# A change to a kernel

A Trainium2 kernel in raw Bass. Each change is traced through the code before it is run; then its result is given, and at the end why.

## The inputs

From the reference program:

~~~python
kernel_name = 'mk_xattn_ffn_d2_seqx_r8_a6c5c4'
~~~

The reference program's inputs, by name, type and shape:

~~~text
x: float32 [4, 256, 256]
ctx_2048: float32 [4, 256, 256]
itok_BxS_0_1023: int32 [4, 256]
mask_BxSxS2_ff0: float32 [4, 256, 256]
L0_xattn_wq: float32 [256, 256]
L0_xattn_bq: float32 [256]
L0_xattn_wk: float32 [256, 256]
L0_xattn_bk: float32 [256]
L0_xattn_wv: float32 [256, 256]
L0_xattn_bv: float32 [256]
L0_xattn_wo: float32 [256, 256]
L0_xattn_bo: float32 [256]
L0_ffn_Wg: float32 [8, 256, 256]
L0_ffn_Wu: float32 [8, 256, 256]
L0_ffn_Wd: float32 [8, 256, 256]
L0_ffn_Wr: float32 [256, 8]
L0_ffn_temperature: float32 [1]
L1_xattn_W_kvc: float32 [256, 64]
L1_xattn_W_dq: float32 [256, 96]
L1_xattn_W_uq: float32 [96, 2048]
L1_xattn_W_qr: float32 [96, 1024]
L1_xattn_W_uk: float32 [64, 2048]
L1_xattn_W_kr: float32 [64, 64]
L1_xattn_W_uv: float32 [64, 2048]
L1_xattn_W_o: float32 [2048, 256]
L1_ffn_ln1_w: float32 [256]
L1_ffn_ln2_w: float32 [256]
L1_ffn_Wq: float32 [256, 4096]
L1_ffn_Wk: float32 [256, 512]
L1_ffn_Wv: float32 [256, 512]
L1_ffn_Wo: float32 [4096, 256]
L1_ffn_Wr: float32 [256, 32]
L1_ffn_expert_bias: float32 [32]
L1_ffn_Wg: float32 [32, 256, 128]
L1_ffn_Wu: float32 [32, 256, 128]
L1_ffn_Wd: float32 [32, 128, 256]
L1_ffn_Wsg: float32 [256, 128]
L1_ffn_Wsu: float32 [256, 128]
L1_ffn_Wsd: float32 [128, 256]
~~~

## The kernel

This version passes the check below. Parts that the changes do not touch are left out, as marked.

~~~python
import math
from contextlib import ExitStack
import concourse.bass as bass
from concourse import mybir
F32 = mybir.dt.float32
F32R = mybir.dt.float32r
BF16 = mybir.dt.bfloat16
I32 = mybir.dt.int32
ALU = mybir.AluOpType
ACT = mybir.ActivationFunctionType
AX_X = mybir.AxisListType.X
P = 128
B, S, D = 4, 256, 256
# ... lines 14 to 24 left out
    def sem(self, name):
        handle = self.stage_ctx.enter_context(self.nc.semaphore(name))
        self.stage_sems.append(handle)
        return handle
# ... lines 29 to 45 left out
def wait_from_one(eng, sem, value):
    if not isinstance(value, int) or value > 0:
# ... lines 48 to 53 left out
class Group:
    def __init__(self, n, outer, inner):
        self.n, self.outer, self.inner = n, outer, inner
def pipelined(eng, outer, inner, begin, step, finish):
    begin(Group(0, 0, 0))
    with eng.Fori(0, outer - 1) as o:
        with eng.Fori(0, inner - 1) as i:
            step(Group(o * inner + i, o, i), Group(o * inner + i + 1, o, i + 1), False)
        step(Group(o * inner + inner - 1, o, inner - 1), Group(o * inner + inner, o + 1, 0), True)
    last = outer - 1
    with eng.Fori(0, inner - 1) as i:
        step(Group(last * inner + i, last, i), Group(last * inner + i + 1, last, i + 1), False)
    finish(Group(outer * inner - 1, last, inner - 1))
class Norm:
    def __init__(self, env, tag, mem, rms_weight=None, dst=None):
# ... lines 69 to 113 left out
    def tensor_transpose(self, pe, banks):
        for b in range(B):
# ... lines 116 to 119 left out
            for k in range(KD):
                for t in range(2):
                    last = pe.transpose(bank[:, k, t, :], self.xn[:, 2 * b + t, k * P:(k + 1) * P], self.e.ident[:])
            last.then_inc(self.s_tr, 1)
    def scalar_hi(self, act, banks, hi):
        for b in range(B):
            act.wait_ge(self.s_tr, b + 1)
            act.activation(hi[:, :, b * S:(b + 1) * S], banks[b % 2][:].rearrange("p (k q) -> p k q", k=KD),
                           ACT.Copy).then_inc(self.s_hi, 1)
# ... lines 129 to 160 left out
def quantised_attention(env):
    nc, dram, x = env.nc, env.dram, env.x
    bank = env.bank
    with ExitStack() as mem:
        sb = lambda n, s, d=F32: env.sb(f"qa_{n}", s, d, mem)
        sem = lambda n: env.sem(f"qa_{n}")
# ... lines 167 to 180 left out
        with ExitStack() as prep:
# ... lines 182 to 210 left out
            def _(act):
                act.wait_ge(s_in, 64)
                act.activation(wkv_hi[:], wkvT[:], ACT.Copy).then_inc(s_hi, 1)
                act.activation(c_hi[:], ctxT[:], ACT.Copy).then_inc(s_hi, 1)
                act.wait_ge(s_rows, 1)
                act.activation(w_rows[:].rearrange("p w d -> p (w d)"), bank[0][:], ACT.Copy).then_inc(s_rowc, 1)
                act.wait_ge(s_wTp, 1)
                act.activation(wT[:].rearrange("p w k d -> p (w k d)"), bank[1][:].bitcast(BF16),
                               ACT.Copy).then_inc(s_wT, 1)
                for n in range(2):
                    act.wait_ge(s_xTp, n + 1)
                    act.activation(xqT[:, :, n * 512:(n + 1) * 512],
                                   bank[n][:].bitcast(BF16).rearrange("p (k q) -> p k q", k=KD), ACT.Copy).then_inc(s_xT, 1)
            @block.vector
            def _(dve):
                dve.wait_ge(s_in, 64)
                wquant.run(dve, wq_wo[:])
                for i in range(4):
                    dve.tensor_scalar(diag[:, i, :], env.ident[:], wquant.scale[:, i:i + 1], None, ALU.mult).then_inc(s_diag, 1)
# ... lines 230 to 242 left out
                dve.tensor_tensor(q_tok[:], q_tok[:], bias_rows[:, 0, :].unsqueeze(1).broadcast_to([P, NT, D]),
# ... lines 244 to 275 left out
        with ExitStack() as loop:
# ... lines 277 to 283 left out
            pT = sl("pT", [P, 2, HG0, S])
            oT = sl("oT", [P, S])
            s_zero = sem("zeros_ready")
            s_dh, s_dl, s_v = sem("parts_hi_ready"), sem("parts_lo_ready"), sem("values_ready")
            s_T, s_Ta, s_Tv = sem("qk_T_in_psum"), sem("q_and_low_keys_copied"), sem("high_keys_copied")
# ... lines 289 to 298 left out
            twice = lambda v: v.unsqueeze(2).broadcast_to([P, HG0, 2, HD0])
            def pT_view(u):
                return pT[:, :, 2 * (u // 2):2 * (u // 2) + 2, (u % 2) * P:(u % 2 + 1) * P]
# ... lines 302 to 315 left out
            def _(act):
                act.wait_ge(s_mask, 16)
                act.wait_ge(s_zero, 2)
                with act.Fori(0, B) as b:
                    with act.Fori(0, NG0) as g:
                        it = b * NG0 + g
                        for t in range(2):
                            act.activation(qd[:, t, :, 0:2, :], twice(slices(q_tok, b, g, t)), ACT.Copy).then_inc(s_dh, 1)
                            act.activation(kd[:, t, :, 0::2, :], twice(slices(kv_tok, b, g, t)), ACT.Copy).then_inc(s_dh, 1)
                        act.wait_ge(s_T, 2 * it + 1)
                        act.activation(kT[0:64, :, 0, :], bank[0][0:64, :].rearrange("p (a n) -> p a n", a=2),
                                       ACT.Copy).then_inc(s_Ta, 1)
                        act.wait_ge(s_T, 2 * it + 2)
                        act.activation(qT[:].rearrange("p a n -> p (a n)"), bank[1][:], ACT.Copy).then_inc(s_Ta, 1)
                        for u in range(4):
# ... lines 331 to 334 left out
                            if u == 2:
                                act.wait_ge(s_pT, 4 * it + 1)
                                act.activation(pT_view(0), pT_bank(0), ACT.Copy).then_inc(s_pTa, 1)
                        act.wait_ge(s_pT, 4 * it + 3)
                        act.activation(pT_view(2), pT_bank(2), ACT.Copy).then_inc(s_pTa, 1)
            @block.vector
            def _(dve):
# ... lines 342 to 344 left out
                with dve.Fori(0, B) as b:
                    with dve.Fori(0, NG0) as g:
# ... lines 347 to 353 left out
                        dve.wait_ge(s_T, 2 * it + 1)
                        dve.tensor_copy(kT[64:P, :, 1, :], bank[0][64:P, :].rearrange("p (a n) -> p a n", a=2)).then_inc(s_Tv, 1)
                        for u in range(4):
                            dve.wait_ge(s_s, 4 * it + u + 1)
                            row = mask[:].rearrange("p t n -> p (t n)")[:, bass.ds(b * 2 * S + (u % 2) * S, S)]
                            dve.scalar_tensor_tensor(prob[:, u], bank[4 + u][:].rearrange("p (j n) -> p j n", j=2), 0.25,
                                                     row.unsqueeze(1).broadcast_to([P, 2, S]),
# ... lines 361 to 374 left out
                        for t in range(2):
                            o4 = bank[2][:, t * P:(t + 1) * P].rearrange("p (a j d) -> p a j d", a=2, j=2)
                            inv = rinv[:, t::2, :].unsqueeze(3).broadcast_to([P, 2, 2, HD0])
# ... lines 378 to 381 left out
            def _(pe):
                with pe.Fori(0, B * NG0) as it:
                    for n, src in ((0, kd), (1, qd)):
                        pe.wait_ge(s_dl, 4 * it + 4)
                        for p in range(2):
                            for t in range(2):
                                last = pe.transpose(bank[n][:, p * S + t * P:p * S + (t + 1) * P],
                                                    src[:, t, 2 * p:2 * p + 2, :, :].rearrange("p h a d -> p (h a d)").bitcast(F32),
                                                    env.ident[:])
                        last.then_inc(s_T, 1)
# ... lines 392 to 397 left out
                    for u in range(4):
# ... lines 399 to 403 left out
                        for k in range(2):
                            for j in range(2):
                                last = pe.transpose(pT_bank(u)[:, k, j, :], prob[:, u, j, k * P:(k + 1) * P], env.ident[:])
                        last.then_inc(s_pT, 1)
                    pe.wait_ge(s_v, 2 * it + 2)
                    for p in range(2):
                        pe.wait_ge(s_pTa, 2 * it + p + 1)
                        pe.wait_ge(s_pTv, 2 * it + p + 1)
                        for k in range(2):
                            last = pe.matmul(bank[p][:], vp[:, k].rearrange("p h d -> p (h d)"),
                                             pT[:, k, 2 * p:2 * p + 2, :].rearrange("p h n -> p (h n)"),
# ... lines 415 to 417 left out
                    for t in range(2):
                        last = pe.transpose(bank[2][:, t * P:(t + 1) * P], oT[:, tokens(t)], env.ident[:])
                    last.then_inc(s_oT, 1)
        with ExitStack() as fin:
# ... lines 422 to 424 left out
            s_oTp, s_oT2, s_y, s_ys, s_add = (sem(n) for n in (
# ... lines 426 to 428 left out
            def _(act):
                for n in range(2):
                    act.wait_ge(s_oTp, n + 1)
                    act.activation(oqT[:, :, n * 512:(n + 1) * 512],
                                   bank[n][:].bitcast(BF16).rearrange("p (k q) -> p k q", k=KD), ACT.Copy).then_inc(s_oT2, 1)
            @block.gpsimd
            def _(pool):
                pool.tensor_tensor(x[:], x[:], bias_rows[:, 3, :].unsqueeze(1).broadcast_to([P, NT, D]),
                                   ALU.add).then_inc(s_add, 1)
            @block.vector
            def _(dve):
                oquant.run(dve, o_tok[:])
                for t in range(NT):
                    dve.wait_ge(s_y, t // 2 * 2 + 2)
# ... lines 443 to 449 left out
            def _(pe):
                pe.wait_ge(oquant.ready, 1)
                turn_rows(pe, oquant, s_oTp)
                for t in range(NT):
# ... lines 454 to 456 left out
                    last.then_inc(s_y, 1)
# ... lines 458 to 460 left out
I = 128
# ... lines 462 to 464 left out
def experts(env, tag, layer):
# ... lines 466 to 471 left out
    with ExitStack() as mem:
        sb = lambda n, s, d=F32: env.sb(f"{tag}_{n}", s, d, mem)
        sem = lambda n: env.sem(f"{tag}_{n}")
# ... lines 475 to 503 left out
        s_const, s_wr, s_stage = sem("const_loaded"), sem("wr_split"), [sem(f"stage_loaded{j}") for j in range(2)]
# ... lines 505 to 521 left out
        def _(sp):
            sp.dma_start(wr[:], dram[f"{tag}_wr"]).then_inc(s_const, 16)
            sp.dma_start(rt_bias[:], dram[f"{tag}_route"]).then_inc(s_const, 16)
            if layer:
                sp.dma_start(rms_w[:], dram["ln2_rows"]).then_inc(s_const, 16)
            else:
                sp.dma_start(before[:], dram["before"]).then_inc(s_const, 16)
            sp.dma_start(sel[:], dram["sel"]).then_inc(s_const, 16)
# ... lines 530 to 542 left out
        def _(pool):
            if layer:
                pool.wait_ge(s_const, n_const)
# ... lines 546 to 562 left out
        def _(act):
            if layer:
                norm.scalar_stats(act)
            act.wait_ge(s_const, n_const)
            act.activation(wr_hi[:], wr[:], ACT.Copy).then_inc(s_wr, 1)
            def hi_half(u, j, it, n):
# ... lines 569 to 571 left out
                act.activation(w_hi[j][:], stage[j][:], ACT.Copy).then_inc(s_hi, 1)
# ... lines 573 to 575 left out
            for c in range(NC):
                act.wait_ge(s_lg, c + 1)
                act.activation(logitT[:, c * CH:(c + 1) * CH], [WB, X7][c][0:32, :], ACT.Copy).then_inc(s_lgc, 1)
# ... lines 579 to 588 left out
            def unit(n):
# ... lines 590 to 594 left out
                act.activation(act_hi[c][:], act_f[:], ACT.Copy).then_inc(s_ahi, 1)
            run_units(act, unit, hi_half, LOOPS, UNITS)
        @block.vector
        def _(dve):
            if layer:
                dve.wait_ge(s_const, n_const)
# ... lines 601 to 610 left out
            row = lambda v, n: v.unsqueeze(2).broadcast_to([P, NT, n])
            if layer == 0:
                inh, e8 = score[:, :, 0:E], [P, NT, E, E]
                by_j = lambda v: v.unsqueeze(2).broadcast_to(e8)
                by_e = lambda v: v.unsqueeze(3).broadcast_to(e8)
                dve.wait_ge(s_const, n_const)
# ... lines 617 to 633 left out
                link(dve.tensor_tensor(pairs[:], pairs[:], before[:].unsqueeze(1).broadcast_to(e8), ALU.mult))
# ... lines 635 to 650 left out
            else:
                dve.wait_ge(s_sc, 1)
                link(dve.tensor_tensor(wrest[:, :, 0:E], score[:], rt_bias[:].unsqueeze(1).broadcast_to([P, NT, E]),
# ... lines 654 to 701 left out
        def _(pe):
# ... lines 703 to 713 left out
            for t in range(NT):
                last = pe.transpose(GATE[:, t * 32:(t + 1) * 32], logitT[:, tokens(t)], env.ident[0:32, 0:32])
# ... lines 716 to 755 left out
            with pe.Fori(0, LOOPS) as it:
                for j in range(2):
# ... lines 758 to 760 left out
                    nxt = (of(it, 1) if j == 0 else of(it + 1, 0))
                    up_part(u + 1, 0, 1 - j, 2 * u + 2, nxt)
# ... lines 763 to 789 left out
HG = 4
NG = H1 // HG
FW = KVC + RD
def latent_attention(env):
    nc, dram, x = env.nc, env.dram, env.x
    with ExitStack() as mem:
        sb = lambda n, s, d=F32: env.sb(f"la_{n}", s, d, mem)
        sem = lambda n: env.sem(f"la_{n}")
        bank = env.bank
# ... lines 799 to 810 left out
        s_val, s_qcp, s_qch, s_qcl = (sem(n) for n in ("vals_ready", "q_cT_in_psum", "q_cT_hi_ready", "q_cT_lo_ready"))
# ... lines 812 to 816 left out
        s_q, s_qc, s_rot, s_roped = sem("q_in_psum"), sem("q_copied"), sem("q_rotated"), sem("q_roped")
# ... lines 818 to 821 left out
        s_o, s_oh, s_ol = sem("oT_in_psum"), sem("oT_hi_ready"), sem("oT_lo_ready")
        s_y, s_add = sem("y_in_psum"), sem("residual_added")
        half = RD // 2
        SCALE = 1.0 / math.sqrt(HD1 + RD)
        with ExitStack() as prep:
# ... lines 827 to 853 left out
            def _(pool):
# ... lines 855 to 860 left out
                pool.wait_ge(s_val, 2)
            @block.scalar
            def _(act):
                act.wait_ge(s_in, n_in)
                act.activation(w_dq_hi[:], w_dq[:], ACT.Copy).then_inc(s_wdq, 1)
                act.activation(wa_hi[:, :, KVC:], qr[:], ACT.Copy, scale=SCALE).then_inc(s_qrh, 1)
                for c in range(2):
                    act.wait_ge(s_kvT, c + 1)
                    act.activation(kvcT[:, c * 512:(c + 1) * 512], kvT_bank[c][0:KVC, :], ACT.Copy).then_inc(s_kvTc, 1)
                for n in range(2):
                    act.wait_ge(s_key, n + 1)
                    act.activation(keys[:, 4 * n:4 * n + 4, :], bank[4 + n][:].rearrange("p (t f) -> p t f", t=4),
                                   ACT.Copy).then_inc(s_keyc, 1)
                act.wait_ge(s_keyc, 2)
                act.activation(vals[:, :, 0, :], keys[:, :, 0:KVC], ACT.Copy).then_inc(s_val, 1)
                for n in range(4):
                    act.wait_ge(s_wap, n + 1)
                    act.activation(wa_hi[:, 4 * n:4 * n + 4, 0:KVC],
                                   bank[6 + n % 2][0:QC, 0:4 * KVC].rearrange("p (h c) -> p h c", h=4),
                                   ACT.Copy, scale=SCALE).then_inc(s_wah, 1)
                for n in range(8):
                    act.wait_ge(s_cp, n + 1)
                    act.activation(c_hi[:, 2 * n:2 * n + 2, :], bank[6 + n % 2][:].rearrange("p (h d) -> p h d", h=2),
                                   ACT.Copy).then_inc(s_ch, 1)
                norm.scalar_hi(act, bank[0:2], h_hi)
                for n in range(2):
                    act.wait_ge(s_kTp, n + 1)
                    act.activation(kT_hi[:, n * 512:(n + 1) * 512], bank[4 + n][:], ACT.Copy).then_inc(s_kTh, 1)
                for c in range(2):
                    act.wait_ge(s_qcp, c + 1)
                    act.activation(qcT_hi[:, c * 512:(c + 1) * 512], bank[2 + c][0:QC, :], ACT.Copy).then_inc(s_qch, 1)
            @block.vector
            def _(dve):
# ... lines 894 to 914 left out
                for t in range(2):
                    cs = lambda v, lo, n: v[:, t, lo:lo + n].unsqueeze(1).broadcast_to([P, B, n])
                    last = dve.tensor_tensor(a4[:, :, t, :], k4[:, :, t, KVC:], cs(key_cos, 0, RD), ALU.mult)
                    dve.tensor_tensor(b4[:, :, t, 0:half], k4[:, :, t, KVC + half:], cs(key_sin, 0, half), ALU.mult)
                    last = dve.tensor_tensor(b4[:, :, t, half:], k4[:, :, t, KVC:KVC + half], cs(key_sin, half, half), ALU.mult)
                    last.then_inc(s_turn, 1)
                dve.wait_ge(s_val, 1)
                dve.tensor_tensor(vals[:, :, 1, :], keys[:, :, 0:KVC], vals[:, :, 0, :].bitcast(F32),
                                  ALU.subtract).then_inc(s_val, 1)
                dve.wait_ge(s_qrh, 1)
                dve.scalar_tensor_tensor(wa_lo[:, :, KVC:], qr[:], SCALE, wa_hi[:, :, KVC:].bitcast(F32),
                                         ALU.mult, ALU.subtract).then_inc(s_qrl, 1)
                for n in range(4):
                    dve.wait_ge(s_wah, n + 1)
                    dve.scalar_tensor_tensor(wa_lo[:, 4 * n:4 * n + 4, 0:KVC],
                                             bank[6 + n % 2][0:QC, 0:4 * KVC].rearrange("p (h c) -> p h c", h=4), SCALE,
# ... lines 931 to 947 left out
                dve.memset(credit[:, 0:1], 0.0).then_inc(s_ol, 1)
                dve.memset(credit[:, 1:2], 0.0).then_inc(s_add, 1)
            @block.tensor
            def _(pe):
# ... lines 952 to 982 left out
                for n in range(2):
                    for j in range(4):
                        last = pe.transpose(bank[4 + n][:, j * P:(j + 1) * P], keys[:, 4 * n + j, :], env.ident[:])
# ... lines 986 to 1008 left out
        oT_hi, oT_lo = sb("oT_hi", [P, HG, S], F32R), sb("oT_lo", [P, HG, S], F32R)
# ... lines 1010 to 1013 left out
        def pT_part(act, it, u):
            act.wait_ge(s_pT, 4 * it + u + 1)
            act.activation(pT_view(pT_hi, u), bank[2 + u % 2][:].rearrange("p (k j n) -> p k j n", k=2, j=2),
                           ACT.Copy).then_inc(s_pTh, 1)
        @block.gpsimd
        def _(pool):
            with pool.Fori(0, B) as b:
# ... lines 1021 to 1024 left out
                with pool.Fori(0, NG) as g:
                    it = b * NG + g
                    for t in range(2):
                        pool.wait_ge(s_rot, 6 * it + 3 * t + 3)
                        pool.tensor_tensor(q[:, t, :, KVC:], rot_a[:, t], rot_b[:, t], ALU.add).then_inc(s_roped, 1)
                    for u in range(4):
                        pool.wait_ge(s_inv, 4 * it + u + 1)
                        pool.tensor_tensor(prob[:, u], prob[:, u], rinv[:, u, :].unsqueeze(2).broadcast_to([P, 2, S]),
                                           ALU.mult).then_inc(s_prob, 1)
        @block.scalar
        def _(act):
            with act.Fori(0, B * NG) as it:
                for t in range(2):
                    act.wait_ge(s_q, 2 * it + t + 1)
                    act.activation(q[:, t], bank[t][:].rearrange("p (h f) -> p h f", h=HG), ACT.Copy).then_inc(s_qc, 1)
                for t in range(2):
                    act.wait_ge(s_qT, 2 * it + t + 1)
                    act.activation(qT_hi[:, t], bank[2 + t][:].rearrange("p (h n) -> p h n", h=HG),
                                   ACT.Copy).then_inc(s_qTh, 1)
# ... lines 1044 to 1052 left out
                for j in range(2):
                    act.wait_ge(s_o, 2 * it + j + 1)
                    act.activation(oT_hi[:, 2 * j:2 * j + 2, :], bank[j][:].rearrange("p (h n) -> p h n", h=2),
                                   ACT.Copy).then_inc(s_oh, 1)
        @block.vector
        def _(dve):
            with dve.Fori(0, B) as b:
                with dve.Fori(0, NG) as g:
                    it = b * NG + g
                    for t in range(2):
                        dve.wait_ge(s_qc, 2 * it + t + 1)
                        cs = lambda v, lo, n: v[:, t, lo:lo + n].unsqueeze(1).broadcast_to([P, HG, n])
                        dve.tensor_tensor(rot_a[:, t], q[:, t, :, KVC:], cs(key_cos, 0, RD), ALU.mult).then_inc(s_rot, 1)
                        dve.tensor_tensor(rot_b[:, t, :, 0:half], q[:, t, :, KVC + half:], cs(key_sin, 0, half),
                                          ALU.mult).then_inc(s_rot, 1)
                        dve.tensor_tensor(rot_b[:, t, :, half:], q[:, t, :, KVC:KVC + half], cs(key_sin, half, half),
                                          ALU.mult).then_inc(s_rot, 1)
# ... lines 1070 to 1089 left out
                    for j in range(2):
                        dve.wait_ge(s_oh, 2 * it + j + 1)
                        dve.tensor_tensor(oT_lo[:, 2 * j:2 * j + 2, :], bank[j][:].rearrange("p (h n) -> p h n", h=2),
                                          oT_hi[:, 2 * j:2 * j + 2, :].bitcast(F32), ALU.subtract).then_inc(s_ol, 1)
                    dve.wait_ge(s_y, it + 1)
# ... lines 1095 to 1099 left out
        def _(pe):
            with pe.Fori(0, B) as b:
                with pe.Fori(0, NG) as g:
# ... lines 1103 to 1105 left out
                    pe.wait_ge(s_ol, 2 * it + 1)
# ... lines 1107 to 1111 left out
                    for t in range(2):
                        pe.wait_ge(s_roped, 2 * it + t + 1)
                        for h in range(HG):
                            last = pe.transpose(bank[2 + t][:, h * P:(h + 1) * P], q[:, t, h, :], env.ident[:])
# ... lines 1116 to 1128 left out
                    for u in range(4):
# ... lines 1130 to 1133 left out
                        for k in range(2):
                            for j in range(2):
                                last = pe.transpose(view[:, k, j, :], prob[:, u, j, k * P:(k + 1) * P], env.ident[:])
# ... lines 1137 to 1145 left out
                    for t in range(2):
                        for h in range(HG):
                            if t == 0 and h % 2 == 0:
                                pe.wait_ge(s_ol, 2 * it + h // 2 + 2)
                            head = bass.ds(g * HG * D + h * D, D)
                            last = split3(pe, bank[4][:, t * D:(t + 1) * D], (oT_hi[:, h, tokens(t)], oT_lo[:, h, tokens(t)]),
                                          (c_hi[:].rearrange("p h d -> p (h d)")[:, head],
                                           c_lo[:].rearrange("p h d -> p (h d)")[:, head]), h == 0, h == HG - 1)
                    last.then_inc(s_y, 1)
NKV, REP, HD = 4, 8, 128
QKV = (REP + 2) * HD
NR = REP + 1
TURNS = [(), (0, 1), (2, 3), (4, 5), (6,), (7,)]
def grouped_attention(env):
    nc, dram, x = env.nc, env.dram, env.x
    SCALE = 1.0 / math.sqrt(HD)
    half = HD // 2
    bank = env.bank
    with ExitStack() as mem:
        sb = lambda n, s, d=F32: env.sb(f"ga_{n}", s, d, mem)
        sem = lambda n: env.sem(f"ga_{n}")
        h_hi, h_lo = sb("h_hi", [P, KD, TOK + S], F32R), sb("h_lo", [P, KD, TOK + S], F32R)
        with ExitStack() as prep:
            rms_w = env.sb("ga_rms_w", [P, D], F32, prep)
            layer_norm = Norm(env, "ga_ln", prep, dst=x)
            norm = Norm(env, "ga", prep, rms_w)
            s_w, s_keep = sem("norm_weight_loaded"), sem("input_kept")
            s_hi_again, s_lo_again = sem("first_batch_hi_again"), sem("first_batch_lo_again")
            block = prep.enter_context(nc.Block())
            @block.sync
            def _(sp):
                sp.dma_start(rms_w[:], dram["ln1_rows"]).then_inc(s_w, 16)
            @block.gpsimd
            def _(pool):
                pool.tensor_copy(env.x_in[:], x[:]).then_inc(s_keep, 1)
                layer_norm.gpsimd_rstd(pool)
                norm.gpsimd_rstd(pool)
            @block.scalar
            def _(act):
                act.wait_ge(layer_norm.s_xn, NT)
                norm.scalar_stats(act)
                norm.scalar_hi(act, bank[0:2], h_hi)
                act.wait_ge(norm.s_hi, 1)
                act.activation(h_hi[:, :, TOK:], h_hi[:, :, 0:S].bitcast(F32), ACT.Copy).then_inc(s_hi_again, 1)
                act.wait_ge(s_hi_again, 1)
            @block.vector
            def _(dve):
                layer_norm.vector_normalise(dve, s_keep)
                dve.wait_ge(s_w, 16)
                norm.vector_normalise(dve)
                norm.vector_lo(dve, bank[0:2], h_hi, h_lo)
                dve.wait_ge(norm.s_lo, B)
                dve.tensor_copy(h_lo[:, :, TOK:], h_lo[:, :, 0:S]).then_inc(s_lo_again, 1)
                dve.wait_ge(s_lo_again, 1)
            @block.tensor
            def _(pe):
                norm.tensor_transpose(pe, bank[0:2])
        cos, sin = sb("cos", [P, 2, HD]), sb("sin", [P, 2, HD])
        causal = sb("causal", [P, P], BF16)
        stage_w, stage_wo = sb("stage_w", [P, KD, QKV]), sb("stage_wo", [P, REP, D])
        w_hi, w_lo = sb("w_hi", [P, KD, QKV], F32R), sb("w_lo", [P, KD, QKV], F32R)
        wo_hi, wo_lo = sb("wo_hi", [P, REP, D], F32R), sb("wo_lo", [P, REP, D], F32R)
        hs_hi, hs_lo = sb("hs_hi", [P, KD, S], F32R), sb("hs_lo", [P, KD, S], F32R)
        qkv = sb("qkv", [P, 2, QKV])
        val = sb("val", [P, 2, HD])
        rot = sb("rot", [P, NR, HD])
        roped = sb("roped", [P, 2, NR, HD])
        T_hi, T_lo = sb("T_hi", [P, NR, S], F32R), sb("T_lo", [P, NR, S], F32R)
        prob = sb("prob", [P, REP, P + S])
        nmax, rsum, rinv = sb("nmax", [P, REP, 2]), sb("rsum", [P, REP, 2]), sb("rinv", [P, REP, 2])
        pT = sb("pT", [P, REP, S + P])
        oT_hi, oT_lo = sb("oT_hi", [P, REP, S], F32R), sb("oT_lo", [P, REP, S], F32R)
        s_const, s_stage, s_stwo = sem("constants_loaded"), sem("w_loaded"), sem("wo_loaded")
        s_whi, s_wlo = sem("w_hi_ready"), sem("w_lo_ready")
# ... lines 1220 to 1226 stand in the diff
        s_pT, s_pTc = sem("pT_in_psum"), sem("pT_copied")
        s_o, s_oh, s_ol = sem("oT_in_psum"), sem("oT_hi_ready"), sem("oT_lo_ready")
        s_y, s_add = sem("y_in_psum"), sem("residual_added")
        CHUNKS = [(1024, 256), (0, 512), (512, 512)]
        NCH = len(CHUNKS)
        TILE_COLS = ((0, slice(0, P)), (1, slice(P, P + S)))
        Y = bank[7]
        block = mem.enter_context(nc.Block())
        @block.sync
        def _(sp):
            for dst, name in ((cos, "ga_cos"), (sin, "ga_sin"), (causal, "causal")):
                sp.dma_start(dst[:], dram[name]).then_inc(s_const, 16)
            sp.dma_start(stage_w[:], dram["ga_w"][0]).then_inc(s_stage, 16)
            sp.dma_start(stage_wo[:], dram["ga_wo"][0]).then_inc(s_stwo, 16)
            with sp.Fori(0, NKV - 1) as g:
                sp.wait_ge(s_whi, NCH * g + NCH)
                sp.wait_ge(s_wlo, NCH * g + NCH)
                sp.dma_start(stage_w[:], dram["ga_w"][g + 1]).then_inc(s_stage, 16)
                sp.wait_ge(s_wohi, g + 1)
                sp.wait_ge(s_wolo, g + 1)
                sp.dma_start(stage_wo[:], dram["ga_wo"][g + 1]).then_inc(s_stwo, 16)
        @block.gpsimd
        def _(pool):
            def wo_low(g):
                pool.wait_ge(s_wohi, g + 1)
                pool.tensor_tensor(wo_lo[:], stage_wo[:], wo_hi[:].bitcast(F32), ALU.subtract).then_inc(s_wolo, 1)
            def normalise(n):
                for h in range(REP):
                    pool.wait_ge(s_inv, REP * n + h + 1)
                    for t, cols in TILE_COLS:
# ... lines 1257 to 1266 stand in the diff
        @block.scalar
        def _(act):
            def w_high(g):
                act.wait_ge(s_stage, 16 * g + 16)
                wait_from_one(act, s_q, 2 * NCH * B * g)
                for lo, w in CHUNKS:
                    act.activation(w_hi[:, :, lo:lo + w], stage_w[:, :, lo:lo + w], ACT.Copy).then_inc(s_whi, 1)
            def wo_high(g):
                act.wait_ge(s_stwo, 16 * g + 16)
                wait_from_one(act, s_y, B * g)
                act.activation(wo_hi[:], stage_wo[:], ACT.Copy).then_inc(s_wohi, 1)
            def project(n, m):
                t, (lo, w) = m // NCH, CHUNKS[m % NCH]
                act.wait_ge(s_q, 2 * NCH * n + m + 1)
                if m == 0:
                    wait_from_one(act, s_val, n)
                act.activation(qkv[:, t, lo:lo + w], bank[m % 2][:, 0:w], ACT.Copy).then_inc(s_qc, 1)
            def pT_copy(n, h):
                act.wait_ge(s_pT, REP * n + h + 1)
                act.activation(pT[:, h, :], bank[2 + h % 2][:, 0:S + P], ACT.Copy).then_inc(s_pTc, 1)
# ... lines 1287 to 1300 stand in the diff
                    act.wait_ge(s_max, 2 * (REP * n + h) + 2)
                    for t, cols in TILE_COLS:
                        act.activation(prob[:, h, cols], bank[4 + h % 4][:, t * S:t * S + (t + 1) * P], ACT.Exp,
                                       bias=nmax[:, h, t:t + 1], accum_out=rsum[:, h, t:t + 1]).then_inc(s_exp, 1)
            def begin(first):
                w_high(0)
                for m in range(2 * NCH):
                    project(0, m)
                wo_high(0)
                turned(0)
                exps(0)
            def step(cur, nxt, edge):
                if edge:
                    w_high(nxt.outer)
                for m in range(2 * NCH):
                    project(nxt.n, m)
                    for h in TURNS[m]:
                        pT_copy(cur.n, h)
                outputs(cur.n)
                turned(nxt.n)
                exps(nxt.n)
                if edge:
                    wo_high(nxt.outer)
            def finish(last):
                for h in range(REP):
                    pT_copy(last.n, h)
                outputs(last.n)
            pipelined(act, NKV, B, begin, step, finish)
        @block.vector
        def _(dve):
            def w_low(g):
                for n, (lo, w) in enumerate(CHUNKS):
                    dve.wait_ge(s_whi, NCH * g + n + 1)
                    dve.tensor_tensor(w_lo[:, :, lo:lo + w], stage_w[:, :, lo:lo + w], w_hi[:, :, lo:lo + w].bitcast(F32),
                                      ALU.subtract).then_inc(s_wlo, 1)
            def batch_slot(n, b):
                wait_from_one(dve, s_q, 2 * NCH * n)
                dve.tensor_copy(hs_hi[:], h_hi[:, :, bass.ds(b * S, S)]).then_inc(s_hs, 1)
                dve.tensor_copy(hs_lo[:], h_lo[:, :, bass.ds(b * S, S)]).then_inc(s_hs, 1)
            def rope(n):
                for t in range(2):
                    dve.wait_ge(s_qc, 2 * NCH * n + NCH * t + NCH)
                    q3 = qkv[:, t, 0:NR * HD].rearrange("p (h f) -> p h f", h=NR)
                    cs = lambda v, lo, w: v[:, t, lo:lo + w].unsqueeze(1).broadcast_to([P, NR, w])
# ... lines 1345 to 1366 stand in the diff
                def inverse(h):
                    dve.wait_ge(s_exp, 2 * (REP * n + h) + 2)
                    dve.reciprocal(rinv[:, h, :], rsum[:, h, :]).then_inc(s_inv, 1)
                for h in range(REP):
                    dve.wait_ge(s_s, REP * n + h + 1)
                    for t in range(2):
                        dve.tensor_reduce(nmax[:, h, t:t + 1], bank[4 + h % 4][:, t * S:t * S + (t + 1) * P], AX_X,
                                          ALU.max, negate=True).then_inc(s_max, 1)
                    if h >= 2:
                        inverse(h - 2)
                inverse(REP - 2)
                inverse(REP - 1)
            def keep_values(n):
                wait_from_one(dve, s_o, 4 * n)
                dve.tensor_copy(val[:], qkv[:, :, NR * HD:]).then_inc(s_val, 1)
            def residual(n, b):
                dve.wait_ge(s_y, n + 1)
                rows2 = x[:, bass.ds(2 * b, 2), :]
                dve.tensor_tensor(rows2, Y[:].rearrange("p (t d) -> p t d", t=2), rows2, ALU.add).then_inc(s_add, 1)
            def begin(first):
                dve.wait_ge(s_const, 48)
                batch_slot(0, 0)
                w_low(0)
                rope(0)
                keep_values(0)
                batch_slot(1, 1)
                turned_low(0)
                maxima(0)
            def step(cur, nxt, edge):
# ... lines 1396 to 1405 stand in the diff
                outputs_low(last.n)
                residual(last.n, last.inner)
            pipelined(dve, NKV, B, begin, step, finish)
            dve.wait_ge(s_add, B * NKV)
        @block.tensor
        def _(pe):
            def project(nxt, m):
                n = nxt.n
                t, (lo, w) = m // NCH, CHUNKS[m % NCH]
                if m == 0:
                    pe.wait_ge(s_hs, 2 * n + 2)
                if m < NCH:
                    pe.wait_ge(s_wlo, NCH * nxt.outer + m + 1)
                if m >= 2:
                    pe.wait_ge(s_qc, 2 * NCH * n + m - 1)
                for k in range(KD):
                    last = split3(pe, bank[m % 2][:, 0:w], (hs_hi[:, k, tokens(t)], hs_lo[:, k, tokens(t)]),
                                  (w_hi[:, k, lo:lo + w], w_lo[:, k, lo:lo + w]), k == 0, k == KD - 1)
                last.then_inc(s_q, 1)
            def turn_probs(n, h):
                pe.wait_ge(s_prob, 2 * (REP * n + h) + 2)
                if h >= 2:
                    pe.wait_ge(s_pTc, REP * n + h - 1)
                for to, src in ((0, 0), (P, P), (S, S)):
                    last = pe.transpose(bank[2 + h % 2][:, to:to + P], prob[:, h, src:src + P], env.ident[:])
                last.then_inc(s_pT, 1)
            def attend(n):
# ... lines 1433 to 1466 stand in the diff
                        wait_from_one(pe, s_add, n)
                    if h >= 4:
                        pe.wait_ge(s_exp, 2 * (REP * n + h - 4) + 2)
                    pe.wait_ge(s_Tl, 5 * n + 2 + h // 2)
                    for t in range(2):
                        out = bank[4 + h % 4][:, t * S:(t + 1) * S]
                        split3(pe, out, (T_hi[:, h, tokens(t)], T_lo[:, h, tokens(t)]),
                               (T_hi[:, REP, :], T_lo[:, REP, :]), True, False)
                        last = pe.matmul(out[:, t * P:(t + 1) * P], env.ident_bf[:], causal[:], start=False, stop=True,
                                         skip_group_check=True)
                    last.then_inc(s_s, 1)
            def begin(first):
# ... lines 1479 to 1485 stand in the diff
                    project(nxt, m)
                    for h in TURNS[m]:
# ... lines 1488 to 1503 stand in the diff
        env = Env(nc, ctx, dram)
        env.x = env.sb("x", [P, NT, D])
        env.x_in = env.sb("x_in", [P, NT, D])
        env.ident, env.ident_bf = env.sb("ident", [P, P]), env.sb("ident_bf", [P, P], BF16)
        env.minus_half = env.sb("minus_half", [P, NT])
        env.bank = [ctx.enter_context(nc.psum_tensor(f"bank{i}", [P, 512], F32)) for i in range(8)]
        s_in, s_out, s_half = env.sem("inputs_loaded"), env.sem("out_stored"), env.sem("minus_half_ready")
        with nc.Block() as block:
            @block.sync
            def _(sp):
                sp.dma_start(env.x[:], dram["x"]).then_inc(s_in, 16)
                sp.dma_start(env.ident[:], dram["ident"]).then_inc(s_in, 16)
                sp.dma_start(env.ident_bf[:], dram["ident_bf"]).then_inc(s_in, 16)
                sp.wait_ge(s_in, 48)
            @block.gpsimd
            def _(pool):
                pool.memset(env.minus_half[:], -0.5).then_inc(s_half, 1)
                pool.wait_ge(s_half, 1)
        if "A" in stages:
            env.stage(lambda: quantised_attention(env))
        if "B" in stages:
            env.stage(lambda: experts(env, "f0", 0))
        if "C" in stages:
            env.stage(lambda: latent_attention(env))
        if "D" in stages:
            env.stage(lambda: grouped_attention(env))
        if "E" in stages:
            env.stage(lambda: experts(env, "f1", 1))
        with nc.Block() as block:
            @block.sync
            def _(sp):
                sp.dma_start(out, env.x[:]).then_inc(s_out, 16)
                sp.wait_ge(s_out, 16)
def rows(v, n=128):
    import numpy as np
    return np.broadcast_to(v, (n,) + v.shape)
def layout(i):
    import numpy as np
    bf = mybir.dt.np(BF16)
    c = lambda a: np.ascontiguousarray(a)
    tok = lambda a: c(a.reshape(NT, P, -1).transpose(1, 0, 2))
    kmaj = lambda w: w.reshape(KD, P, -1).transpose(1, 0, 2)
    d = {}
    d["x"] = tok(i["x"])
    d["ident"] = np.eye(P, dtype=np.float32)
    d["ident_bf"] = np.eye(P).astype(bf)
    def unit_weights(g, u, w):
        return np.concatenate([kmaj(g).reshape(P, -1), kmaj(u).reshape(P, -1), w], axis=1)
    g, u, w = i["L0_ffn_Wg"], i["L0_ffn_Wu"], i["L0_ffn_Wd"]
    d["f0_weights"] = c(np.stack([unit_weights(g[e][:, f], u[e][:, f], w[e][f]) for e in range(8)
                                  for f in (slice(0, 128), slice(128, 256))]))
    g, u, w = i["L1_ffn_Wg"], i["L1_ffn_Wu"], i["L1_ffn_Wd"]
    d["f1_weights"] = c(np.stack([unit_weights(g[e], u[e], w[e]) for e in range(32)]
                                 + [unit_weights(i["L1_ffn_Wsg"], i["L1_ffn_Wsu"], i["L1_ffn_Wsd"])]))
    for tag, r in (("f0", i["L0_ffn_Wr"]), ("f1", i["L1_ffn_Wr"])):
        pad = np.zeros((P, KD, P), np.float32)
        pad[:, :, :r.shape[1]] = kmaj(r)
        d[f"{tag}_wr"] = pad
    d["f0_route"] = c(np.broadcast_to(i["L0_ffn_temperature"], (P, 32)))
    d["f1_route"] = c(rows(i["L1_ffn_expert_bias"]))
    d["ln2_rows"] = c(rows(i["L1_ffn_ln2_w"]))
    d["before"] = c(rows(np.tril(np.ones((8, 8), np.float32), -1)))
    sel = np.zeros((3, RW, RW, P), np.float32)
    for e in range(RW):
        sel[:, e, e, :] = 1
    d["sel"] = sel.reshape(3 * RW, RW * P).astype(bf)
    d["wq_wo"] = c(np.concatenate([i[f"L0_xattn_w{n}"].reshape(2, P, D) for n in "qo"]).transpose(1, 0, 2))
    d["wkvT"] = c(np.concatenate([kmaj(i[f"L0_xattn_w{n}"].T) for n in "kv"], axis=2))
    d["l0_bias"] = c(rows(np.stack([i[f"L0_xattn_b{n}"] for n in "qkvo"])))
    d["mask"] = tok(i["mask_BxSxS2_ff0"])
    d["ctxT"] = c(i["ctx_2048"].reshape(TOK, KD, P).transpose(2, 1, 0))
# ... lines 1575 to 1587 left out
    wq = kmaj(i["L1_ffn_Wq"]).reshape(P, KD, NKV, REP * HD)
    wk, wv = (kmaj(i[f"L1_ffn_W{n}"]).reshape(P, KD, NKV, HD) for n in "kv")
    d["ga_w"] = c(np.concatenate([wq, wk, wv], axis=3).transpose(2, 0, 1, 3))
    d["ga_wo"] = c(i["L1_ffn_Wo"].reshape(NKV, REP, HD, D).transpose(0, 2, 1, 3))
    d["ln1_rows"] = c(rows(i["L1_ffn_ln1_w"]))
    d["ga_cos"], d["ga_sin"] = rotary(HD)
    d["causal"] = np.where(np.tril(np.ones((P, P), bool)), 0.0, NEG).astype(bf)
    return d
def rotary(width):
    import numpy as np
    half = width // 2
    freq = (np.float32(1.0) / np.float32(10000.0) ** (np.arange(half, dtype=np.float32) / np.float32(half)))
# ... lines 1600 to 1602 left out
    cos, sin = np.cos(ang.astype(np.float64)), np.sin(ang.astype(np.float64))
    return lay(cos, cos), lay(-sin, sin)
# ... lines 1605 to 1617 left out
~~~

## The check

Each version is built for the chip and then run in the instruction-level simulator with its race detector on. The run must end, and the outputs must be finite and agree with the reference within bounds. A version can fail by a data race, a semaphore race, a deadlock, NaN or inf, wrong values, a read of memory that it has not written, or a refusal by the build. The simulator fills memory that was never written with NaN and refuses most reads of bytes that still belong to an earlier tile. The race detector takes semaphore waits and drains, with what follows from them, as order. Queue order serves between TensorE's matmuls and transposes, except in the row-tile case below; on another engine it does not order a compute instruction's write after an earlier compute instruction's read, whatever the distance. It also counts as data races, when nothing orders them, two engines on one PSUM bank and 32-partition quadrant, reads included; two matmuls from different row tiles of one tiling mode into one bank and quadrant; and two Pool instructions in which different Q7 cores both read or both write the same 16 partitions, the cores being counted from each operand's start partition. A wait on an engine's compute instruction covers its earlier compute instructions. Most reads of SBUF or PSUM bytes last written under another tensor's name are refused, padding included.

## Change 1, to the kernel above

~~~diff
--- before.py
+++ after.py
@@ -1220,7 +1220,7 @@
         s_wohi, s_wolo = sem("wo_hi_ready"), sem("wo_lo_ready")
         s_hs = sem("batch_slot_ready")
         s_q, s_qc, s_rot, s_rope = sem("qkv_in_psum"), sem("qkv_copied"), sem("qkv_rotated"), sem("qkv_roped")
-        s_val = sem("values_ready")
+        s_val, s_prot = sem("values_ready"), sem("qkv_upper_rotated")
         s_T, s_Th, s_Tl = sem("T_in_psum"), sem("T_hi_ready"), sem("T_lo_ready")
         s_s, s_max, s_exp, s_inv, s_prob = (sem(n) for n in (
             "scores_in_psum", "max_ready", "exp_ready", "row_inverse_ready", "prob_ready"))
@@ -1257,10 +1257,21 @@
                         pool.tensor_tensor(prob[:, h, cols], prob[:, h, cols],
                                            rinv[:, h, t:t + 1].broadcast_to([P, cols.stop - cols.start]),
                                            ALU.mult).then_inc(s_prob, 1)
+            def rotate(n):
+                for t in range(2):
+                    pool.wait_ge(s_qc, 2 * NCH * n + NCH * t + NCH)
+                    if t or not isinstance(n, int):
+                        pool.wait_ge(s_rope, 2 * n + t)
+                    pool.tensor_tensor(rot[:, :, half:], qkv[:, t, 0:NR * HD].rearrange("p (h f) -> p h f", h=NR)[:, :, 0:half],
+                                       sin[:, t, half:].unsqueeze(1).broadcast_to([P, NR, half]),
+                                       ALU.mult).then_inc(s_prot, 1)
             def step(cur, nxt, edge):
+                rotate(nxt.n)
                 normalise(nxt.n)
                 if edge:
                     wo_low(nxt.outer)
+            pool.wait_ge(s_const, 48)
+            rotate(0)
             wo_low(0)
             normalise(0)
             pipelined(pool, NKV, B, lambda first: None, step, lambda last: None)
@@ -1287,14 +1298,14 @@
             def outputs(n):
                 for p in range(4):
                     act.wait_ge(s_o, 4 * n + p + 1)
-                    act.activation(oT_hi[:, 2 * p:2 * p + 2, :], bank[p % 2][:].rearrange("p (h n) -> p h n", h=2),
+                    act.activation(oT_hi[:, 2 * p:2 * p + 2, :], bank[p][:].rearrange("p (h n) -> p h n", h=2),
                                    ACT.Copy).then_inc(s_oh, 1)
             def turned(n):
                 act.wait_ge(s_T, 5 * n + 1)
-                act.activation(T_hi[:, REP, :], bank[2][:, 0:S], ACT.Copy).then_inc(s_Th, 1)
+                act.activation(T_hi[:, REP, :], bank[0][:, 0:S], ACT.Copy).then_inc(s_Th, 1)
                 for i in range(4):
                     act.wait_ge(s_T, 5 * n + i + 2)
-                    act.activation(T_hi[:, 2 * i:2 * i + 2, :], bank[3 - i % 2][:].rearrange("p (h n) -> p h n", h=2),
+                    act.activation(T_hi[:, 2 * i:2 * i + 2, :], bank[1 - i % 2][:].rearrange("p (h n) -> p h n", h=2),
                                    ACT.Copy, scale=SCALE).then_inc(s_Th, 1)
             def exps(n):
                 for h in range(REP):
@@ -1345,22 +1356,22 @@
                     dve.tensor_tensor(roped[:, t], q3, cs(cos, 0, HD), ALU.mult).then_inc(s_rot, 1)
                     wait_from_one(dve, s_rope, 2 * n + t)
                     dve.tensor_tensor(rot[:, :, 0:half], q3[:, :, half:], cs(sin, 0, half), ALU.mult).then_inc(s_rot, 1)
-                    dve.tensor_tensor(rot[:, :, half:], q3[:, :, 0:half], cs(sin, half, half), ALU.mult).then_inc(s_rot, 1)
-                    dve.wait_ge(s_rot, 6 * n + 3 * t + 3)
+                    dve.wait_ge(s_rot, 4 * n + 2 * t + 2)
+                    dve.wait_ge(s_prot, 2 * n + t + 1)
                     dve.tensor_tensor(roped[:, t], roped[:, t], rot[:], ALU.add).then_inc(s_rope, 1)
             def outputs_low(n):
                 for p in range(4):
                     dve.wait_ge(s_oh, 4 * n + p + 1)
-                    dve.tensor_tensor(oT_lo[:, 2 * p:2 * p + 2, :], bank[p % 2][:].rearrange("p (h n) -> p h n", h=2),
+                    dve.tensor_tensor(oT_lo[:, 2 * p:2 * p + 2, :], bank[p][:].rearrange("p (h n) -> p h n", h=2),
                                       oT_hi[:, 2 * p:2 * p + 2, :].bitcast(F32), ALU.subtract).then_inc(s_ol, 1)
             def turned_low(n):
                 dve.wait_ge(s_Th, 5 * n + 1)
-                dve.tensor_tensor(T_lo[:, REP, :], bank[2][:, 0:S], T_hi[:, REP, :].bitcast(F32),
+                dve.tensor_tensor(T_lo[:, REP, :], bank[0][:, 0:S], T_hi[:, REP, :].bitcast(F32),
                                   ALU.subtract).then_inc(s_Tl, 1)
                 for i in range(4):
                     dve.wait_ge(s_Th, 5 * n + i + 2)
                     dve.scalar_tensor_tensor(T_lo[:, 2 * i:2 * i + 2, :],
-                                             bank[3 - i % 2][:].rearrange("p (h n) -> p h n", h=2), SCALE,
+                                             bank[1 - i % 2][:].rearrange("p (h n) -> p h n", h=2), SCALE,
                                              T_hi[:, 2 * i:2 * i + 2, :].bitcast(F32),
                                              ALU.mult, ALU.subtract).then_inc(s_Tl, 1)
             def maxima(n):
@@ -1396,10 +1407,10 @@
                 if edge:
                     w_low(nxt.outer)
                 rope(nxt.n)
-                batch_slot(nxt.n + 1, nxt.inner + 1)
                 outputs_low(cur.n)
                 keep_values(nxt.n)
                 turned_low(nxt.n)
+                batch_slot(nxt.n + 1, nxt.inner + 1)
                 residual(cur.n, cur.inner)
                 maxima(nxt.n)
             def finish(last):
@@ -1433,34 +1444,32 @@
                 pe.wait_ge(s_val, n + 1)
                 for p in range(4):
                     pe.wait_ge(s_pTc, REP * n + 2 * p + 2)
-                    if p >= 2:
-                        pe.wait_ge(s_ol, 4 * n + p - 1)
-                    o3 = bank[p % 2][:].rearrange("p (h n) -> p h n", h=2)
-                    pe.matmul(bank[p % 2][:], val[:, 0, :], pT[:, 2 * p:2 * p + 2, 0:S],
+                    o3 = bank[p][:].rearrange("p (h n) -> p h n", h=2)
+                    pe.matmul(bank[p][:], val[:, 0, :], pT[:, 2 * p:2 * p + 2, 0:S],
                               start=True, stop=False, skip_group_check=True)
                     pe.matmul(o3[:, :, P:], val[:, 1, :], pT[:, 2 * p:2 * p + 2, S:],
                               start=False, stop=True, skip_group_check=True).then_inc(s_o, 1)
-            def turn_heads(n):
+            def turn_key(n):
                 for t in range(2):
                     pe.wait_ge(s_rope, 2 * n + t + 1)
-                    last = pe.transpose(bank[2][:, t * P:(t + 1) * P], roped[:, t, REP, :], env.ident[:])
+                    last = pe.transpose(bank[0][:, t * P:(t + 1) * P], roped[:, t, REP, :], env.ident[:])
                 last.then_inc(s_T, 1)
-                for i in range(4):
-                    if i >= 1:
-                        pe.wait_ge(s_Tl, 5 * n + i)
-                    for j in range(2):
-                        for t in range(2):
-                            last = pe.transpose(bank[3 - i % 2][:, j * S + t * P:j * S + (t + 1) * P],
-                                                roped[:, t, 2 * i + j, :], env.ident[:])
-                    last.then_inc(s_T, 1)
-            def output(n):
-                for t in range(2):
-                    for h in range(REP):
-                        if t == 0 and h % 2 == 0:
-                            pe.wait_ge(s_ol, 4 * n + h // 2 + 1)
+            def turn_heads(n, i):
+                if i >= 1:
+                    pe.wait_ge(s_Tl, 5 * n + i)
+                for j in range(2):
+                    for t in range(2):
+                        last = pe.transpose(bank[1 - i % 2][:, j * S + t * P:j * S + (t + 1) * P],
+                                            roped[:, t, 2 * i + j, :], env.ident[:])
+                last.then_inc(s_T, 1)
+            def output(n, i):
+                pe.wait_ge(s_ol, 4 * n + i + 1)
+                for h in (2 * i, 2 * i + 1):
+                    for t in range(2):
                         last = split3(pe, Y[:, t * D:(t + 1) * D], (oT_hi[:, h, tokens(t)], oT_lo[:, h, tokens(t)]),
                                       (wo_hi[:, h, :], wo_lo[:, h, :]), h == 0, h == REP - 1)
-                last.then_inc(s_y, 1)
+                if i == 3:
+                    last.then_inc(s_y, 1)
             def scores(n):
                 for h in range(REP):
                     if h == 3:
@@ -1479,7 +1488,9 @@
                 pe.wait_ge(s_const, 48)
                 for m in range(2 * NCH):
                     project(first, m)
-                turn_heads(0)
+                turn_key(0)
+                for i in range(4):
+                    turn_heads(0, i)
                 scores(0)
             def step(cur, nxt, edge):
                 for m in range(2 * NCH):
@@ -1488,16 +1499,20 @@
                         turn_probs(cur.n, h)
                 pe.wait_ge(s_qc, 2 * NCH * nxt.n + 2 * NCH)
                 attend(cur.n)
-                turn_heads(nxt.n)
+                pe.wait_ge(s_ol, 4 * cur.n + 2)
+                turn_key(nxt.n)
                 pe.wait_ge(s_wolo, cur.outer + 1)
-                output(cur.n)
+                for i in range(4):
+                    turn_heads(nxt.n, i)
+                    output(cur.n, i)
                 scores(nxt.n)
             def finish(last):
                 for h in range(REP):
                     turn_probs(last.n, h)
                 attend(last.n)
                 pe.wait_ge(s_wolo, NKV)
-                output(last.n)
+                for i in range(4):
+                    output(last.n, i)
             pipelined(pe, NKV, B, begin, step, finish)
 def program(nc, dram, out, stages=("A", "B", "C", "D", "E")):
     with ExitStack() as ctx:
~~~

### Trace

1. The hunks in order.
 - Semaphores: adds `s_prot`.
 - Pool: new `rotate(n)` writes `rot[:, :, half:]` from `qkv` and `sin`, increments `s_prot`, and waits on `s_qc` and `s_rope`. It runs before `normalise`.
 - ACT: `outputs` reads `bank[p]` instead of `bank[p % 2]`. `turned` reads bank 0 for the key and `bank[1 - i % 2]` for heads.
 - DVE: `rope` loses one multiply, so its `s_rot` target becomes `4 * n + 2 * t + 2`, and it waits on `s_prot`. `outputs_low` and `turned_low` follow the bank changes. `batch_slot` moves behind `turned_low`.
 - PE: `attend` writes banks 0 to 3 and drops `pe.wait_ge(s_ol, 4 * n + p - 1)`. `turn_heads` is split into `turn_key` and `turn_heads(n, i)`. `output` is split into four parts with `t` now the inner loop. `begin`, `step` and `finish` call the new forms.

2. Pool `rotate`. For n = 0, t = 0 it waits `s_qc` >= 3, with no `s_rope` wait because nothing has read `rot` yet. For t = 1 it waits `s_rope` >= 1, the DVE add that read `rot` for t = 0. For n = 1 it waits `s_rope` >= 2 and then 3. Pool writes the upper half and DVE the lower half, so the bytes are disjoint. DVE adds only after `s_prot` >= 2n + t + 1. Could ACT overwrite `qkv` while Pool reads it? `project(n, 0)` waits `s_val` >= n; `keep_values` runs after `rope`, which waited on `s_prot`. `sin` is covered by `pool.wait_ge(s_const, 48)`. Operands are SBUF only, which GpSimd may touch.

3. `s_rot`. DVE now increments twice per t: n = 0 gives 2 and 4, and n = 15 gives 62 and 64. The target 4n + 2t + 2 matches.

4. Banks 0 and 1 in `step`. `attend(cur)` fills banks 0 and 1, and then `pe.wait_ge(s_ol, 4 * cur.n + 2)` waits for DVE's second subtraction. Each subtraction waited on `s_oh`, so the ACT reads are finished too. `turn_key` in bank 0 and `turn_heads(n, 0)` in bank 1 are therefore free to write. `turn_heads(n, 1)` returns to bank 0 after `s_Tl` >= 5n + 1, the key's subtraction; i = 2 and i = 3 wait on `s_Tl` 5n + 2 and 5n + 3, which free banks 1 and 0. The next trip's `project` writes banks 0 and 1 after `scores`, whose h = 6 and 7 waited `s_Tl` >= 5n + 5. This use is ordered.

5. Banks 2 and 3 in `step`. `turn_probs` puts heads 0, 2, 4, 6 in bank 2 and heads 1, 3, 5, 7 in bank 3; ACT's `pT_copy` reads them. At p = 2, `attend` waits only `s_pTc` >= 8n + 6, meaning heads 0 to 5 are copied, yet head 6 also sits in bank 2. Is the copy of head 6 done? PE waited `pe.wait_ge(s_qc, 2 * NCH * nxt.n + 2 * NCH)` just before `attend`, which is the copy for m = 5. ACT issues `pT_copy` of head 6 after m = 4 (`TURNS[4]` is `(6,)`), before m = 5, and a wait on an engine's compute instruction covers its earlier compute instructions. At p = 3, `s_pTc` >= 8n + 8 covers head 7 in bank 3. Every `step` trip is ordered.

6. Banks 2 and 3 in `finish`, n = 15. PE runs `turn_probs(15, h)` for h = 0 to 7 and then `attend(15)` with no `s_qc` wait.
 - `turn_probs(15, 6)` writes bank 2 after `s_pTc` >= 125 and raises `s_pT` to 127.
 - `turn_probs(15, 7)` waits `s_pTc` >= 126, so heads up to 5 are copied, and writes bank 3.
 - `attend`: `s_val` >= 16 was raised in the preceding trip by DVE. p = 0 waits `s_pTc` >= 122, p = 1 waits 124, and p = 2 waits `s_pTc` >= 120 + 4 + 2 = 126.
 - The p = 2 matmul writes all of `bank[2]` with `start=True`. ACT's `pT_copy(15, 6)` reads `bank[2][:, 0:S + P]` after `s_pT` >= 127 and raises `s_pTc` to 127.
 No PE wait before the p = 2 write asks for 127, so this write and that read are unordered. The earlier form wrote banks 0 and 1 here and never met `pT_copy`. The Trainium skill's PSUM page says a TensorE write against a ScalarE read of one bank and quadrant is a collision that hardware does not arbitrate, so a wait is required. This is a data race and a bank conflict, and head 6's probabilities can be lost as well.

7. Could another wait close it? `s_prob` for head 7 is Pool's work, and Pool's chain goes back to `s_inv` and `s_exp`, which precede ACT's `finish` copies. DVE's `outputs_low` comes later than p = 0. None of these covers `pT_copy(15, 6)`, so the suspicion stands.

8. Banks 2 and 3 afterwards. The next trip's `turn_probs(…, 0)` writes bank 2 after `output(cur, 3)`, which waited `s_ol` >= 4n + 4, so the bank 2 and 3 results are read.

9. `output` accumulation. Both halves of `Y` lie in bank 7, 512 fp32 in all. The new order is (h 0, t 0), (h 0, t 1), (h 1, t 0). Both h = 0 calls pass start as `h == 0`. The PSUM page states that `first_mm` clears the bits of the whole 2 KiB bank over the quadrants written. The start for t = 1 therefore clears the bits of t = 0's columns, and the first matmul of (h 1, t 0) overwrites head 0's contribution instead of adding to it. The first token half of every batch and group loses head 0. The previous loop finished t = 0 before starting t = 1. The body of `split3` is left out, but its last two arguments are plainly start and stop. This gives finite wrong values, seen only when the outputs are compared.

10. Deadlock. PE's `turn_key` needs `s_ol`, and DVE reaches `outputs_low` after `rope`, which needs Pool's `rotate`, which needs only `s_qc` and `s_rope`. `batch_slot` waits `s_q` >= 6(n + 1), already projected, and raises `s_hs` before the next trip's `project`. ACT does `outputs` and then `turned`, matching PE. No cycle appears.

11. Two faults are found. The lost head 0 is certain but shows as a value error after the run. The write to `bank[2]` in `finish` against `pT_copy(15, 6)` is unordered on every schedule, and the race detector meets it during the run. Whether the builder objects to the interleaved groups cannot be told from the printed lines. The forecast is a data race, with wrong values as the next most likely report.

Verdict before the run: it fails with a data race (chance of passing: 2 in 100).

### Result

The version failed with a data race.

~~~text
PsumBankConflict: PSUM bank conflict (core 0): PE WRITE(bank0) and the earlier Activation READ(bank0) both use PSUM bank 0, partitions 0-31, and nothing orders them: the earlier instruction is Activation instruction #690 and engine PE is only synchronized with Activation instructions through #689.
Prior Instruction I-2839 : ACT Activation wait:S[ga_qkv_in_psum]>=5 out=[dt.float32@ga_qkv_set+1280:[[2560, 128], [1, 512]]] in=[dt.float32@bank0_set:[[512, 128], [1, 512]], 0, 1, 0] func=ActivationFunctionType.Copy  update:S[ga_qkv_copied]++1
Current Instruction I-4221 :  PE Matmult wait:S[ga_qkv_roped]>=1 out=[dt.float32@bank0_set:[[512, 128], [1, 128]]] in=[dt.float32@ident_set:[[128, 128], [1, 128]], dt.float32@ga_roped_set+1024:[[2304, 128], [1, 128]]] start_tensor_calc=True stop_tensor_calc=True is_transpose=True tile_size=(128, 128) tile_position=(0, 0) 
~~~

## Trying a fix

The read is ACT's copy for m = 4 of `project(0, m)`, `s_q` >= 5, out of bank 0. The write is the first transpose of `turn_key(0)`, which waits only `s_rope` >= 1; that add rests on `s_qc` >= 3. PE's last `s_qc` wait, at m = 5, asks for 4, so m = 3 is instruction #689 and m = 4 is #690. The change moved the key from bank 2 to bank 0; `step` waits for all six copies, `begin` does not. A wait for `2 * NCH` before `turn_key(0)` supplies them and leaves `step` alone. Also mended: step 6's p = 2 write, by waiting for all eight copies, and step 9's interleaved starts, by running the second token half's group after the first has closed.

~~~diff
--- before.py
+++ after.py
@@ -1444,5 +1444,5 @@
                 pe.wait_ge(s_val, n + 1)
                 for p in range(4):
-                    pe.wait_ge(s_pTc, REP * n + 2 * p + 2)
+                    pe.wait_ge(s_pTc, REP * n + (2 * p + 2 if p < 2 else REP))
                     o3 = bank[p][:].rearrange("p (h n) -> p h n", h=2)
                     pe.matmul(bank[p][:], val[:, 0, :], pT[:, 2 * p:2 * p + 2, 0:S],
@@ -1465,6 +1465,6 @@
             def output(n, i):
                 pe.wait_ge(s_ol, 4 * n + i + 1)
-                for h in (2 * i, 2 * i + 1):
-                    for t in range(2):
+                for t, heads in ((0, (2 * i, 2 * i + 1)), (1, range(REP) if i == 3 else ())):
+                    for h in heads:
                         last = split3(pe, Y[:, t * D:(t + 1) * D], (oT_hi[:, h, tokens(t)], oT_lo[:, h, tokens(t)]),
                                       (wo_hi[:, h, :], wo_lo[:, h, :]), h == 0, h == REP - 1)
@@ -1489,4 +1489,5 @@
                 for m in range(2 * NCH):
                     project(first, m)
+                pe.wait_ge(s_qc, 2 * NCH)
                 turn_key(0)
                 for i in range(4):
~~~

ACT makes all six copies in `begin` before anything that needs `turn_key(0)`, so the new wait is met. All eight `turn_probs` precede `attend`, so `s_pTc` reaches 8n + 8. The first half of `Y` still accumulates between the head transposes, and the second half starts only after the first has ended, with one `s_y` increment per batch. The remaining risk is an order hidden in left-out lines. Chance of passing: 88 in 100.

The patched version passed the check.

The run confirms that the patched version passes; it was not run on a chip. It proves no hunk alone. The patch cures the race in `begin`, and by the code the write of step 6. The p = 2 wait asks for 8 copies where 7 would do. In `output`, the calls for t = 1 now all follow `turn_heads(nxt.n, 3)`, so that half of the interleaving is given up. That hunk rests on `split3`, whose body is left out.

## Why change 1 failed

The deciding rule, in the check's terms and in the Trainium skill's PSUM page, is that two engines on one bank and quadrant need an order. By that page a chip does not arbitrate, so an overlap there can corrupt the read; the transpose could also overwrite m = 4 unread. Before the change the key went to `bank[2]`, which no projection uses, so `begin` needed no wait on the last copies.

The trace in hindsight. The outcome was reached by a different race. Step 6 finds that `finish` leaves head 6's copy uncovered (126 waited, 127 needed). Its numbers hold, but the run stopped earlier, so that race was not run.

Step 4 examined "Banks 0 and 1 in `step`" only; the banks of PE's `begin`, whose new calls step 1 lists, were never traced.

Step 11, "Two faults are found", misses the fault in `begin`. Its claim that "the race detector meets it during the run", said of the write in `finish`, is false: the race in `begin` is met first and ends the run.

The patched version has neither fault of steps 6 and 9. Its wait for p = 2 asks for 120 + 8 = 128, and its `output` starts the t = 1 group only after the t = 0 group has ended. Step 9's loss of head 0 was not run; it rests on `split3`, whose body is left out.

To carry over. When a change moves a PSUM tile onto banks another stage uses, check the last read of each bank separately in the prologue, the loop trip and the epilogue: a wait in `step` comes too late for `begin`, and in `finish` it covers only what it had waited for, not reads that come after it.
